# A change to a kernel

A Trainium2 kernel in raw Bass for eight cores. Each change is traced through the code before it is run; then its result is given, and at the end why.

## The inputs

From the reference program:

~~~python
kernel_name = 'mk_xattn_ffn_d1_seqx_r4_00b82a'
~~~

The reference program's inputs, by name, type and shape, before any split over the cores:

~~~text
x: float32 [8, 100, 512]
ctx_2048: float32 [8, 361, 512]
L0_xattn_Wq: float32 [512, 512]
L0_xattn_Wk: float32 [512, 512]
L0_xattn_Wv: float32 [512, 512]
L0_ffn_gate_w: float32 [16, 512]
L0_ffn_w_gate: float32 [16, 352, 512]
L0_ffn_w_up: float32 [16, 352, 512]
L0_ffn_w_down: float32 [16, 512, 352]
~~~

## The kernel

This version passes the check below. Parts that the changes do not touch are left out, as marked.

~~~python
import math
from contextlib import ExitStack
import concourse.bass as bass
from concourse import mybir
F32 = mybir.dt.float32
F32R = mybir.dt.float32r
F16 = mybir.dt.float16
I32 = mybir.dt.int32
ALU = mybir.AluOpType
ACT = mybir.ActivationFunctionType
AX = mybir.AxisListType
CORES = 8
P = 128
CHUNK = 512
LN_EPS = 1e-5
RMS_EPS = 1e-6
TOP_K = 6
GUESS_SCALE = -0.5 * math.log(2.0) / 2 ** 23
GUESS_BIAS = 0.5 * math.log(2.0) * (127 - 0.043)
def xattn_moe_program(nc, x, ctx_t, w_kqv, gate_t, w_moe, eye, out):
    N, D = x.shape
    _, KT, M = ctx_t.shape
    E = gate_t.shape[2]
    UNITS = w_moe.shape[0]
    CHUNKS = UNITS // 3
    FE = CHUNKS * CHUNK // E
    FT = CHUNK // P
    H = 32
    HD = D // H
    HV = HD + 1
    MT = [(r, min(P, M - r)) for r in range(0, M, P)]
    MTS = len(MT)
    PAIRS = H // 2
    GH = 4
    QUAD = 32
    HG = H // GH
    STEP = [(g, t) for t in range(2) for g in range(2)] + [(2, 0), (2, 1)] + [(g, 2) for g in range(3)]
    STEP += [(g, t) for g in range(3, HG) for t in range(MTS)]
    STEPS = len(STEP)
    LAST_STEP = [STEP.index((g, MTS - 1)) for g in range(HG)]
    SB, PR = 3, 5
    OB, AB = 2, 3
    OUT_GROUPS = [range(0, 4), range(4, 6), range(6, 7), range(7, HG)]
    ITEMS = [("k", 0), ("q", 0), ("k", 1), ("k", 2)]
    ROWS = [N if kind == "q" else MT[t][1] for kind, t in ITEMS]
    CASES = [(0, 0), (0, 1), (1, 0)]
    RAW, RAW_LATER = 7, 2
    RAW_ALL = RAW + RAW_LATER
    FIRST_LATER = 10
    SLOT_ORDER = [2, 3, 0, 1, 4, 5]
    SLOTS = len(SLOT_ORDER)
    SLOT_K, SLOT_V = 0, 1
    HI_ON_DVE = (0, 1, 2)
    assert D == KT * P == CHUNK and MTS == 3 and UNITS * CHUNK == 3 * E * FE and FT == KT and GH * QUAD == P and HV <= QUAD
    order = []
    for j in range(CHUNKS):
        order += [(j, 0), (j, 1)] + ([(j - 1, 2)] if j else [])
    order.append((CHUNKS - 1, 2))
    unit_at = {unit: u for u, unit in enumerate(order)}
    with ExitStack() as ctx:
        def sem(name):
            return ctx.enter_context(nc.semaphore(name))
        def tensors(stack):
            return (lambda name, shape, dt=F32: stack.enter_context(nc.sbuf_tensor(name, shape, dt)),
                    lambda name, shape, dt=F32: stack.enter_context(nc.psum_tensor(name, shape, dt)))
        sb, _ = tensors(ctx)
        id32 = sb("id32", [P, P])
        id16 = sb("id16", [P, P], F16)
        gate_w = sb("gate_w", [P, KT, E])
# ... lines 70 to 73 left out
        h_parts = [sb("h_hi", [P, KT, N], F32R), sb("h_lo", [P, KT, N], F32R)]
        stats_h, mv_h, rstd_hb = sb("stats_h", [N, len(OUT_GROUPS), 6]), sb("mv_h", [N, 2]), sb("rstd_hb", [N, 2])
        top_l, top_s = sb("top_l", [N, 8]), sb("top_s", [N, 8])
        neg_m, pinv = sb("neg_m", [N, 1]), sb("pinv", [N, 2])
# ... lines 78 to 80 left out
        carrier = sb("carrier", [1, 1])
        raw = [sb(f"raw{i}", [P, KT, CHUNK]) for i in range(RAW)]
        parts = [[sb(f"w_hi{i}", [P, KT, CHUNK], F32R), sb(f"w_lo{i}", [P, KT, CHUNK], F32R)] for i in range(3)]
        staging = ExitStack()
        sb, _ = tensors(staging)
        w_k, w_q, w_v = [sb(f"w_{n}", [P, KT, D]) for n in "kqv"]
        staging.close()
        sb, _ = tensors(ctx)
        parts.append([sb("w_hi3", [P, KT, CHUNK], F32R), sb("w_lo3", [P, KT, CHUNK], F32R)])
        probs = [sb(f"probs{i}", [P, GH * N]) for i in range(PR)]
        lg, pexp, cw, rest = sb("lg", [N, E]), sb("pexp", [N, E]), sb("cw", [N, E]), sb("rest", [N, E + 2])
        proj_base, proj = nc.sbuf_base, ExitStack()
        sb, _ = tensors(proj)
# ... lines 94 to 99 left out
        stats_x, mv_x, rstd_xb = sb("stats_x", [N, 6]), sb("mv_x", [N, 2]), sb("rstd_xb", [N, 2])
        sq = [sb(f"sq{i}", [P, H, HV]) for i in range(2)]
        ms, guess, rinv = [sb(name, [P, len(ITEMS), H]) for name in ("ms", "guess", "rinv")]
        nt = [sb(f"nt{i}", [P, H]) for i in range(3)]
        proj_bytes = nc.sbuf_base - proj_base
        proj.close()
        sb, _ = tensors(ctx)
        parts += [[sb(f"w_hi{i}", [P, KT, CHUNK], F32R), sb(f"w_lo{i}", [P, KT, CHUNK], F32R)] for i in (4, 5)]
        att = ExitStack()
        sb, ps = tensors(att)
        sb("proj_left", [P, (proj_base + proj_bytes - nc.sbuf_base + 3) // 4])
        k_t = sb("k_t", [P, PAIRS, M], F16)
        q_blk = sb("q_blk", [P, PAIRS, 2 * N], F16)
        v_ext = sb("v_ext", [P, MTS, H * HV + QUAD - HV])
        o_t = [sb(f"o_t{i}", [P, N]) for i in range(2)]
        o_inv = sb("o_inv", [N, H])
        kq_bank = ps("kq_bank", [P, 4, 512])
        tr_bank = [ps(f"tr_bank{i}", [P, 8 * P], F16) for i in range(2)]
        v_bank = ps("v_bank", [P, 2, 512])
        att.close()
        banks = ExitStack()
        _, ps = tensors(banks)
        s_bank = ps("s_bank", [P, SB, 512])
        o_bank = ps("o_bank", [P, OB, 512])
        acc_bank = ps("acc_bank", [P, AB, 512])
        banks.close()
        sb, ps = tensors(ctx)
        raw += [sb(f"raw{i}", [P, KT, CHUNK]) for i in range(RAW, RAW_ALL)]
        a_parts = [[sb(f"a_hi{i}", [P, FT, N], F32R), sb(f"a_lo{i}", [P, FT, N], F32R)] for i in range(2)]
        silu_g = [sb(f"silu_g{i}", [N, CHUNK]) for i in range(2)]
        act = [sb(f"act{i}", [N, CHUNK]) for i in range(2)]
        tail = ExitStack()
        _, ps = tensors(tail)
        ps("later_g_bank", [P, 2, 512])
        ht_bank = ps("ht_bank", [P, 2, 512])
        tail.close()
        _, ps = tensors(ctx)
        g_bank = ps("g_bank", [P, 2, 512])
        u_bank = ps("u_bank", [P, 2, 512])
        y_bank = ps("y_bank", [P, 512])
        lg_bank = ps("lg_bank", [P, 512])
        at_bank = ps("at_bank", [P, 2, 512])
        eye_in, gate_in, x_in = sem("eye_in"), sem("gate_in"), sem("x_in")
        c_in, wk_in = [sem(f"c_in{k}") for k in range(KT)], [sem(f"wk_in{k}") for k in range(KT)]
        wq_in, wv_in = [sem(f"wq_in{k}") for k in range(KT)], [sem(f"wv_in{i}") for i in range(2)]
        raw_in = [sem(f"raw_in{i}") for i in range(RAW_ALL)]
        consts, id16_made, table_loaded = sem("consts"), sem("id16_made"), sem("table_loaded")
        bn_x, var_x, rstd_x, xn_made = sem("bn_x"), sem("var_x"), sem("rstd_x"), sem("xn_made")
        xt_done, xt_made = sem("xt_done"), sem("xt_made")
        kq_done, v_done = sem("kq_done"), sem("v_done")
        c_hi_made, c_lo_made, wk_hi_made, wk_lo_made = sem("c_hi_made"), sem("c_lo_made"), sem("wk_hi_made"), sem("wk_lo_made")
        wv_hi_made, wv_lo_made = sem("wv_hi_made"), sem("wv_lo_made")
        warm_made, sq_made, sums_made = sem("warm_made"), sem("sq_made"), sem("sums_made")
        guess_made, newton = sem("guess_made"), sem("newton")
        rinv_made, kn_made, p_hi_made, p_lo_made = sem("rinv_made"), sem("kn_made"), sem("p_hi_made"), sem("p_lo_made")
        tr_done, k_doubled = sem("tr_done"), sem("k_doubled")
        evacuated = [sem(f"evacuated{r}") for r in range(2)]
        v_copied, scores_done, probs_made, pv_done = sem("v_copied"), sem("scores_done"), sem("probs_made"), sem("pv_done")
        acc_copied, o_done = sem("acc_copied"), sem("o_done")
        o_inv_made, o_normed, x1_made = sem("o_inv_made"), sem("o_normed"), sem("x1_made")
        bn_h, var_h, rstd_h, hn_made = sem("bn_h"), sem("var_h"), sem("rstd_h"), sem("hn_made")
        ht_done, ht_made, h_hi_made, h_lo_made = sem("ht_done"), sem("ht_made"), sem("h_hi_made"), sem("h_lo_made")
        lg_done, lg_made, negm_made, pexp_made = sem("lg_done"), sem("lg_made"), sem("negm_made"), sem("pexp_made")
        gate_step, rest_made, cw_made = sem("gate_step"), sem("rest_made"), sem("cw_made")
        hi_made, hi_made_dve, lo_made = sem("hi_made"), sem("hi_made_dve"), sem("lo_made")
        g_done, u_done, d_done = sem("g_done"), sem("u_done"), sem("d_done")
        silu_made, act_made = sem("silu_made"), sem("act_made")
        at_done, a_hi_made, a_lo_made = sem("at_done"), sem("a_hi_made"), sem("a_lo_made")
        y_done, y_made, out_written = sem("y_done"), sem("y_made"), sem("out_written")
        block = ctx.enter_context(nc.Block())
        def wait(eng, semaphore, value):
            if value > 0:
                eng.wait_ge(semaphore, value)
        def carry_wait():
            nc.vector.memset(carrier[:, :], 0.0)
        def raw_index(u):
            if u < FIRST_LATER:
                return u % RAW
            n = (u - FIRST_LATER) % RAW_ALL
            return RAW + n if n < RAW_LATER else (FIRST_LATER + n - RAW_LATER) % RAW
        def raw_before(u):
            return max((n for n in range(u) if raw_index(n) == raw_index(u)), default=None)
        def wait_raw(eng, u):
            eng.wait_ge(raw_in[raw_index(u)], 16 * sum(raw_index(n) == raw_index(u) for n in range(u + 1)))
        def part(u, which):
            return parts[SLOT_ORDER[u % SLOTS]][which]
        def slot_free(eng, u):
            if u >= SLOTS:
                j, which = order[u - SLOTS]
                eng.wait_ge((g_done, u_done, d_done)[which], j + 1)
            elif SLOT_ORDER[u] in (SLOT_K, 3):
                eng.wait_ge(kq_done, len(ITEMS))
            elif SLOT_ORDER[u] == SLOT_V:
                eng.wait_ge(v_done, MTS)
            elif SLOT_ORDER[u] in (4, 5):
                eng.wait_ge(v_done, MTS)
                eng.wait_ge(tr_done, 2 * len(ITEMS))
        def turned(p, r):
            rows, src = ROWS[p], tr_bank[r][:, :].rearrange("p (a t) -> p a t", a=8)
            pairs = slice(8 * r, 8 * r + 8)
            if ITEMS[p][0] == "k":
                r0 = MT[ITEMS[p][1]][0]
                return [(k_t[:, pairs, r0:r0 + rows], src[:, :, 0:rows])]
            return [(q_blk[64 * h:64 * h + 64, pairs, h * N:(h + 1) * N], src[64 * h:64 * h + 64, :, 0:N]) for h in range(2)]
        def v_product(t):
            bank = v_bank[:, t, :] if t < 2 else kq_bank[:, len(ITEMS) - 1, :]
            return bank[0:MT[t][1], :]
        def hi_count(u):
            return sum((n in HI_ON_DVE) == (u in HI_ON_DVE) for n in range(u + 1))
        def last_y(i):
            return (lg_bank[0:N, 0:D // 2], g_bank[0:N, CHUNKS % 2, 0:D // 2])[i]
        def segments(j):
            cuts = sorted({0, CHUNK} | {e * FE - j * CHUNK for e in range(E) if 0 < e * FE - j * CHUNK < CHUNK})
            return [(a, b, (j * CHUNK + a) // FE) for a, b in zip(cuts, cuts[1:])]
        @block.sync
        def _(sp):
            for k in range(KT):
                sp.dma_start(c_t[:, k, :], ctx_t[:, k, :]).then_inc(c_in[k], 16)
                sp.dma_start(w_k[:, k, :], w_kqv[0][:, k, :]).then_inc(wk_in[k], 16)
                if k == 0:
                    sp.dma_start(x_in_sb[:, :], x).then_inc(x_in, 16)
                    sp.dma_start(id32[:, :], eye).then_inc(eye_in, 16)
            for k in range(KT):
                sp.dma_start(w_q[:, k, :], w_kqv[1][:, k, :]).then_inc(wq_in[k], 16)
            for i in range(2):
                ks = slice(i * KT // 2, (i + 1) * KT // 2)
                sp.dma_start(w_v[:, ks, :], w_kqv[2][:, ks, :]).then_inc(wv_in[i], 16)
            sp.dma_start(gate_w[:, :, :], gate_t).then_inc(gate_in, 16)
            for u, (j, which) in enumerate(order):
                i, before = raw_index(u), raw_before(u)
                if before is not None:
                    sp.wait_ge(lo_made, before + 1)
                elif i >= RAW:
                    sp.wait_ge(scores_done, STEPS)
                sp.dma_start(raw[i][:, :, :], w_moe[3 * j + which]).then_inc(raw_in[i], 16)
            for i in range(2):
                cols = slice(i * D // 2, (i + 1) * D // 2)
                sp.wait_ge(y_made, i + 1)
                sp.dma_start(out[:, cols], x1[:, cols]).then_inc(out_written, 16)
            sp.wait_ge(out_written, 2 * 16)
        @block.gpsimd
        def _(pool):
            nc.gpsimd.memset(minus_half[:, :], -0.5).then_inc(consts, 1)
            nc.gpsimd.memset(guess_bias[:, :], GUESS_BIAS).then_inc(consts, 1)
            nc.gpsimd.memset(ms[:, :, :], 1.0).then_inc(consts, 1)
            for i in range(2):
                nc.gpsimd.memset(sq[i][:, :, HD:HV], RMS_EPS).then_inc(consts, 1)
            pool.wait_ge(consts, 2)
            def layer_scale(rstd_b, var_made, scale_made):
                pool.wait_ge(var_made, 1)
                nc.gpsimd.tensor_tensor(rstd_b[:, 1:2], rstd_b[:, 0:1], minus_half[0:N, 0:1], ALU.pow).then_inc(scale_made, 1)
            layer_scale(rstd_xb, var_x, rstd_x)
            nc.gpsimd.memset(q_blk[:, :, :], 0.0).then_inc(consts, 1)
            nc.gpsimd.memset(v_ext[:, :, 0:H * HV].rearrange("p t (h v) -> p t h v", v=HV)[:, :, :, HD:HV], 1.0).then_inc(consts, 1)
            nc.gpsimd.memset(v_ext[:, :, H * HV:], 0.0).then_inc(consts, 1)
            nc.gpsimd.memset(sc_ext[:, E:E + 1], -1.0).then_inc(consts, 1)
            nc.gpsimd.memset(sc_ext[:, E + 1:E + 2], -2.0).then_inc(consts, 1)
            nc.gpsimd.memset(top_s[:, TOP_K:TOP_K + 1], -1.0).then_inc(consts, 1)
            nc.gpsimd.memset(top_s[:, TOP_K + 1:8], -2.0).then_inc(consts, 1)
            for p in range(len(ITEMS)):
                v, y, done = ms[:, p, :], guess[:, p, :], 7 * p
                pool.wait_ge(guess_made, p + 1)
                wait(pool, rinv_made, p)
                for k in range(2):
                    nc.gpsimd.tensor_tensor(nt[0][:, :], v, y, ALU.mult).then_inc(newton, 1)
                    pool.wait_ge(newton, done + 4 * k + 1)
                    nc.gpsimd.tensor_tensor(nt[1][:, :], nt[0][:, :], y, ALU.mult).then_inc(newton, 1)
                    pool.wait_ge(newton, done + 4 * k + 2)
                    nc.gpsimd.tensor_scalar(nt[0][:, :], nt[1][:, :], -0.5, 1.5, ALU.mult, ALU.add).then_inc(newton, 1)
                    pool.wait_ge(newton, done + 4 * k + 3)
                    if k == 0:
                        nc.gpsimd.tensor_tensor(nt[2][:, :], nt[0][:, :], y, ALU.mult).then_inc(newton, 1)
                        pool.wait_ge(newton, done + 4)
                        y = nt[2][:, :]
                    else:
                        nc.gpsimd.tensor_tensor(rinv[:, p, :], nt[0][:, :], y, ALU.mult).then_inc(rinv_made, 1)
            layer_scale(rstd_hb, var_h, rstd_h)
        CONSTS_SQ, CONSTS_Q, CONSTS_V, CONSTS_TOP = 5, 6, 8, 12
        @block.scalar
        def _(sc):
            sc.wait_ge(consts, 2)
            nc.scalar.activation(neg_m[:, :], guess_bias[0:N, :], ACT.Exp).then_inc(table_loaded, 1)
            sc.wait_ge(table_loaded, 1)
            def split_hi(u):
                wait_raw(sc, u)
                slot_free(sc, u)
                nc.scalar.activation(part(u, 0)[:, :, :], raw[raw_index(u)][:, :, :], ACT.Copy).then_inc(hi_made, 1)
            def squares(p):
                rows = ROWS[p]
                sc.wait_ge(kq_done, p + 1)
                wait(sc, sums_made, p - 1)
                if p == 0:
                    sc.wait_ge(consts, CONSTS_SQ)
                nc.scalar.activation(sq[p % 2][0:rows, :, 0:HD], kq_bank[0:rows, p, :].rearrange("p (h d) -> p h d", d=HD),
                                     ACT.Square, scale=float(HD) ** -0.5).then_inc(sq_made, 1)
            def rsqrt_guess(p):
                sc.wait_ge(sums_made, p + 1)
                nc.scalar.activation(guess[:, p, :], ms[:, p, :].bitcast(I32), ACT.Exp, scale=GUESS_SCALE,
                                     bias=guess_bias[:, :]).then_inc(guess_made, 1)
            def part_hi(p):
                rows, q = ROWS[p], ITEMS[p][0] == "q"
                sc.wait_ge(kn_made, p + 1)
                src = kn[p % 2][0:rows, :].rearrange("p (h d) -> p h d", d=HD)
                if q:
                    dst, src = q_stack[:, :, 0:2, :], src.unsqueeze(2).broadcast_to([rows, H, 2, HD])
                else:
                    if ITEMS[p][1] == 2:
                        sc.wait_ge(tr_done, 2)
                    dst = k_stack[ITEMS[p][1] % 2][0:rows, :, 0, :]
                nc.scalar.activation(dst, src, ACT.Copy).then_inc(p_hi_made, 1)
            def evacuate(p, r):
                sc.wait_ge(tr_done, 2 * p + r + 1)
                for dst, src in turned(p, r):
                    last = nc.scalar.activation(dst, src, ACT.Copy)
                last.then_inc(evacuated[r], 1)
            def copy_v(t):
                rows = MT[t][1]
                sc.wait_ge(v_done, t + 1)
                nc.scalar.activation(v_ext[0:rows, t, 0:H * HV].rearrange("p (h v) -> p h v", v=HV)[:, :, 0:HD], v_product(t).rearrange("p (h d) -> p h d", d=HD),
                                     ACT.Copy).then_inc(v_copied, 1)
            def exps(s):
                rows = MT[STEP[s][1]][1]
                sc.wait_ge(scores_done, s + 1)
                if s == 0:
                    sc.wait_ge(wv_lo_made, 2)
                wait(sc, pv_done, s - PR + 1)
                nc.scalar.activation(probs[s % PR][0:rows, :], s_bank[0:rows, s % SB, 0:GH * N], ACT.Exp,
                                     scale=float(HD) ** -0.5).then_inc(probs_made, 1)
            def copy_acc(g):
                sc.wait_ge(pv_done, LAST_STEP[g] + 1)
                wait(sc, o_done, g - 1)
                nc.scalar.activation(o_t[g % 2][:, :], acc_bank[:, (g + 1) % AB, 0:N], ACT.Copy).then_inc(acc_copied, 1)
            def context_hi(i):
                ks = slice(i * KT // 2, (i + 1) * KT // 2)
                for k in range(i * KT // 2, (i + 1) * KT // 2):
                    sc.wait_ge(c_in[k], 16)
                nc.scalar.activation(c_parts[0][:, ks, :], c_t[:, ks, :], ACT.Copy).then_inc(c_hi_made, 1)
            def value_weights_hi(i):
                ks = slice(i * KT // 2, (i + 1) * KT // 2)
                sc.wait_ge(wv_in[i], 16)
                nc.scalar.activation(parts[SLOT_V][0][:, ks, :], w_v[:, ks, :], ACT.Copy).then_inc(wv_hi_made, 1)
            def key_weights_hi(i):
                ks = slice(i * KT // 2, (i + 1) * KT // 2)
                for k in range(i * KT // 2, (i + 1) * KT // 2):
                    sc.wait_ge(wk_in[k], 16)
                nc.scalar.activation(parts[SLOT_K][0][:, ks, :], w_k[:, ks, :], ACT.Copy).then_inc(wk_hi_made, 1)
            for i in range(2):
                context_hi(i)
# ... lines 348 to 362 left out
            part_hi(2)
            sc.wait_ge(consts, CONSTS_Q)
            evacuate(1, 1)
            copy_v(0)
            exps(0)
            part_hi(3)
            exps(1)
            copy_v(1)
            evacuate(2, 1)
            for s in range(2, STEPS):
                exps(s)
                if s == 7:
                    copy_v(2)
                for g in range(HG - 1):
                    if s == LAST_STEP[g] + (2 if g > 2 else 3):
                        copy_acc(g)
            copy_acc(HG - 1)
            split_hi(3)
            for i in range(2):
                sc.wait_ge(ht_done, i + 1)
                ks = slice(i * KT // 2, (i + 1) * KT // 2)
                nc.scalar.activation(h_parts[0][:, ks, :].rearrange("p k t -> p (k t)"), ht_bank[:, i, 0:KT // 2 * N],
                                     ACT.Copy).then_inc(h_hi_made, 1)
            for i in range(2):
                ks = slice(i * KT // 2, (i + 1) * KT // 2)
                sc.wait_ge(h_lo_made, i + 1)
                nc.scalar.activation(ht[:, ks, :].rearrange("p k t -> p (k t)"), ht_bank[:, i, 0:KT // 2 * N], ACT.Copy).then_inc(ht_made, 1)
            split_hi(4)
            sc.wait_ge(negm_made, 1)
            nc.scalar.activation(pexp[:, :], lg[:, :], ACT.Exp, bias=neg_m[:, :], accum_out=pinv[:, 0:1]).then_inc(pexp_made, 1)
            def act_hi(j):
                sc.wait_ge(at_done, j + 1)
                if j >= 2:
                    sc.wait_ge(d_done, j - 1)
                nc.scalar.activation(a_parts[j % 2][0][:, :, :].rearrange("p k t -> p (k t)"), at_bank[:, j % 2, 0:FT * N],
                                     ACT.Copy).then_inc(a_hi_made, 1)
            sc.wait_ge(rstd_h, 1)
            ahead = 5
            for j in range(CHUNKS):
                if j > 0:
                    act_hi(j - 1)
                sc.wait_ge(g_done, j + 1)
                wait(sc, act_made, j - 1)
                nc.scalar.activation(silu_g[j % 2][:, :], g_bank[0:N, j % 2, :], ACT.Silu, scale=rstd_hb[:, 1:2]).then_inc(silu_made, 1)
                mine = range(ahead, min(ahead + (3 if j > 0 else 2), UNITS))
                ahead = mine.stop
                for u in mine:
# ... lines 410 to 412 left out
        def _(dve):
            def split_hi(u):
                wait_raw(dve, u)
                slot_free(dve, u)
                nc.vector.tensor_copy(part(u, 0)[:, :, :], raw[raw_index(u)][:, :, :]).then_inc(hi_made_dve, 1)
            def split_lo(u):
                dve.wait_ge(hi_made_dve if u in HI_ON_DVE else hi_made, hi_count(u))
                nc.vector.tensor_tensor(part(u, 1)[:, :, :], raw[raw_index(u)][:, :, :], part(u, 0)[:, :, :].bitcast(F32),
                                        ALU.subtract).then_inc(lo_made, 1)
            def sums(p):
                rows = ROWS[p]
                dve.wait_ge(sq_made, p + 1)
                if p == 0:
                    dve.wait_ge(consts, CONSTS_SQ)
                nc.vector.tensor_reduce(ms[0:rows, p, :], sq[p % 2][0:rows, :, :], AX.X, ALU.add).then_inc(sums_made, 1)
            def normed(p):
                rows = ROWS[p]
                dve.wait_ge(rinv_made, p + 1)
                wait(dve, p_hi_made, p - 1)
                wait(dve, p_lo_made, p - 1)
                nc.vector.tensor_tensor(kn[p % 2][0:rows, :].rearrange("p (h d) -> p h d", d=HD),
                                        kq_bank[0:rows, p, :].rearrange("p (h d) -> p h d", d=HD),
                                        rinv[0:rows, p, :].unsqueeze(2).broadcast_to([rows, H, HD]), ALU.mult).then_inc(kn_made, 1)
            def part_lo(p):
# ... lines 437 to 439 left out
                if q:
                    lo, hi = q_stack[:, :, 2:4, :], q_stack[:, :, 0:2, :]
                    src = src.unsqueeze(2).broadcast_to([rows, H, 2, HD])
                else:
                    stack = k_stack[ITEMS[p][1] % 2]
                    lo, hi = stack[0:rows, :, 1, :], stack[0:rows, :, 0, :]
                nc.vector.tensor_tensor(lo, src, hi, ALU.subtract).then_inc(p_lo_made, 1)
                if not q:
                    dve.wait_ge(p_lo_made, p + 1)
                    nc.vector.tensor_copy(stack[0:rows, :, 2:4, :].rearrange("p h s d -> p h (s d)"),
                                          stack[0:rows, :, 0:2, :].rearrange("p h s d -> p h (s d)")).then_inc(k_doubled, 1)
            def evacuate(p, r):
                dve.wait_ge(tr_done, 2 * p + r + 1)
                for dst, src in turned(p, r):
                    last = nc.vector.tensor_copy(dst, src)
                last.then_inc(evacuated[r], 1)
            def outputs(b):
                groups = OUT_GROUPS[b]
                heads = slice(groups[0] * GH, (groups[-1] + 1) * GH)
                cols = slice(heads.start * HD, heads.stop * HD)
                dve.wait_ge(o_done, groups[-1] + 1)
                acc = o_bank[0:N, b % OB, 0:len(groups) * P].rearrange("p (h v) -> p h v", v=QUAD)
                nc.vector.reciprocal(o_inv[:, heads].unsqueeze(2), acc[:, :, HD:HV]).then_inc(o_inv_made, 1)
                dve.wait_ge(o_inv_made, b + 1)
                nc.vector.tensor_tensor(x1[:, cols].rearrange("p (h d) -> p h d", d=HD), acc[:, :, 0:HD],
                                        o_inv[:, heads].unsqueeze(2).broadcast_to([N, len(groups) * GH, HD]), ALU.mult).then_inc(o_normed, 1)
                dve.wait_ge(o_normed, b + 1)
                nc.vector.tensor_tensor(x1[:, cols], x1[:, cols], x_in_sb[:, cols], ALU.add).then_inc(x1_made, 1)
                dve.wait_ge(x1_made, b + 1)
                nc.vector.bn_stats(stats_h[:, b, :], x1[:, cols]).then_inc(bn_h, 1)
            def context_lo(i):
                ks = slice(i * KT // 2, (i + 1) * KT // 2)
                dve.wait_ge(c_hi_made, i + 1)
                nc.vector.tensor_tensor(c_parts[1][:, ks, :], c_t[:, ks, :], c_parts[0][:, ks, :].bitcast(F32),
                                        ALU.subtract).then_inc(c_lo_made, 1)
            def key_weights_lo(i):
                ks = slice(i * KT // 2, (i + 1) * KT // 2)
                dve.wait_ge(wk_hi_made, i + 1)
                nc.vector.tensor_tensor(parts[SLOT_K][1][:, ks, :], w_k[:, ks, :], parts[SLOT_K][0][:, ks, :].bitcast(F32),
                                        ALU.subtract).then_inc(wk_lo_made, 1)
            def value_weights_lo(i):
                ks = slice(i * KT // 2, (i + 1) * KT // 2)
                dve.wait_ge(wv_hi_made, i + 1)
                nc.vector.tensor_tensor(parts[SLOT_V][1][:, ks, :], w_v[:, ks, :], parts[SLOT_V][0][:, ks, :].bitcast(F32),
                                        ALU.subtract).then_inc(wv_lo_made, 1)
# ... lines 485 to 496 left out
            dve.wait_ge(eye_in, 16)
            nc.vector.tensor_copy(id16[:, :], id32[:, :]).then_inc(id16_made, 1)
            for i in range(2):
                context_lo(i)
# ... lines 501 to 514 left out
            normed(2)
            dve.wait_ge(consts, CONSTS_Q)
            evacuate(1, 0)
            part_lo(2)
# ... lines 519 to 529 left out
            for b in range(len(OUT_GROUPS)):
                outputs(b)
            dve.wait_ge(bn_h, len(OUT_GROUPS))
            carry_wait()
            nc.vector.bn_aggr(mv_h[:, :], stats_h[:, :, :].rearrange("p b s -> p (b s)")).then_inc(bn_h, 1)
            dve.wait_ge(bn_h, len(OUT_GROUPS) + 1)
            for i in range(2):
                cols = slice(i * D // 2, (i + 1) * D // 2)
# ... lines 538 to 555 left out
            dve.wait_ge(gate_step, 2)
            dve.wait_ge(consts, CONSTS_TOP)
            nc.vector.tensor_scalar(sc_ext[:, 0:E], pexp[:, :], pinv[:, 1:2], None, ALU.mult).then_inc(gate_step, 1)
            dve.wait_ge(gate_step, 3)
# ... lines 560 to 571 left out
            def act_lo(j):
                dve.wait_ge(a_hi_made, j + 1)
                a = a_parts[j % 2]
                nc.vector.tensor_tensor(a[1][:, :, :].rearrange("p k t -> p (k t)"), at_bank[:, j % 2, 0:FT * N],
                                        a[0][:, :, :].bitcast(F32).rearrange("p k t -> p (k t)"), ALU.subtract).then_inc(a_lo_made, 1)
            ahead = 4
            for j in range(CHUNKS):
# ... lines 579 to 586 left out
                dve.wait_ge(u_done, j + 1)
                wait(dve, at_done, j - 1)
                for a, b, e in segments(j):
                    last = nc.vector.scalar_tensor_tensor(act[j % 2][:, a:b], u_bank[0:N, j % 2, a:b], cw[:, e:e + 1],
# ... lines 591 to 596 left out
            nc.vector.tensor_tensor(x1[:, :], x1[:, :], y_bank[0:N, :], ALU.add).then_inc(x1_made, 1)
            dve.wait_ge(x1_made, len(OUT_GROUPS) + 1)
            for i in range(2):
                cols = slice(i * D // 2, (i + 1) * D // 2)
# ... lines 601 to 603 left out
        def _(pe):
            def project_q():
                pe.wait_ge(xt_made, 1)
                for k in range(KT):
                    pe.wait_ge(wq_in[k], 16)
                    last = nc.tensor.matmul(kq_bank[0:N, 1, :], xt[:, k, :], w_q[:, k, :], start=(k == 0), stop=(k == KT - 1))
                last.then_inc(kq_done, 1)
            def project_k(p, ks=range(KT)):
                r0, rows = MT[ITEMS[p][1]]
                for k in ks:
                    i = 2 * k // KT
                    if p == 0:
                        pe.wait_ge(c_in[k], 16)
                        pe.wait_ge(wk_in[k], 16)
                        last = nc.tensor.matmul(kq_bank[0:rows, p, :], c_t[:, k, r0:r0 + rows], w_k[:, k, :],
                                                start=(k == 0), stop=(k == KT - 1))
                    else:
                        pe.wait_ge(c_lo_made, i + 1)
                        pe.wait_ge(wk_lo_made, i + 1)
                        for n, (a, b) in enumerate(CASES):
                            last = nc.tensor.matmul(kq_bank[0:rows, p, :], c_parts[a][:, k, r0:r0 + rows], parts[SLOT_K][b][:, k, :],
                                                    start=(k == 0 and n == 0), stop=(k == KT - 1 and n == 2))
                if ks[-1] == KT - 1:
                    last.then_inc(kq_done, 1)
            def project_v(t, ks=range(KT)):
                r0, rows = MT[t]
                if t == 2:
                    pe.wait_ge(kn_made, len(ITEMS))
                for k in ks:
                    pe.wait_ge(wv_lo_made, 2 * k // KT + 1)
                    for n, (a, b) in enumerate(CASES):
                        last = nc.tensor.matmul(v_product(t), c_parts[a][:, k, r0:r0 + rows], parts[SLOT_V][b][:, k, :],
                                                start=(k == 0 and n == 0), stop=(k == KT - 1 and n == 2))
                if ks[-1] == KT - 1:
                    last.then_inc(v_done, 1)
            def stack_transposes(p):
                rows = ROWS[p]
                if ITEMS[p][0] == "q":
                    pe.wait_ge(p_lo_made, p + 1)
                else:
                    pe.wait_ge(k_doubled, ITEMS[p][1] + 1)
                for r in range(2):
                    wait(pe, evacuated[r], p)
                    for a in range(8):
                        h = 2 * (8 * r + a)
                        stack = q_stack if ITEMS[p][0] == "q" else k_stack[ITEMS[p][1] % 2]
                        pair = stack[0:rows, h:h + 2, :, :].rearrange("p h s d -> p (h s d)")
                        last = nc.tensor.transpose(tr_bank[r][:, a * P:a * P + rows], pair, id16[0:rows, 0:rows])
                    last.then_inc(tr_done, 1)
            def scores(s):
                g, t = STEP[s]
                r0, rows = MT[t]
                if s < SB:
                    pe.wait_ge(kn_made, s + 1)
                if g == 0:
                    for r in range(2):
                        pe.wait_ge(evacuated[r], t + 2)
                wait(pe, probs_made, s - SB + 1)
                for a in range(GH // 2):
                    pair = GH // 2 * g + a
                    last = nc.tensor.matmul(s_bank[0:rows, s % SB, a * 2 * N:(a + 1) * 2 * N], k_t[:, pair, r0:r0 + rows],
                                            q_blk[:, pair, :], start=True, stop=True)
                last.then_inc(scores_done, 1)
            def values(s):
                g, t = STEP[s]
                rows = MT[t][1]
                pe.wait_ge(probs_made, s + 1)
                if g < 2:
                    pe.wait_ge(v_copied, max(t, g) + 1)
                if t == 0:
                    wait(pe, acc_copied, g - AB + 1)
                for i in range(GH):
                    col = (g * GH + i) * HV
                    last = nc.tensor.matmul(acc_bank[i * QUAD:(i + 1) * QUAD, (g + 1) % AB, 0:N], v_ext[0:rows, t, col:col + QUAD],
                                            probs[s % PR][0:rows, i * N:(i + 1) * N], start=(t == 0), stop=(t == MTS - 1))
                last.then_inc(pv_done, 1)
            def turn(g):
                pe.wait_ge(acc_copied, g + 1)
                b = [g in groups for groups in OUT_GROUPS].index(True)
                wait(pe, o_normed, b - OB + 1)
                n = g - OUT_GROUPS[b][0]
                nc.tensor.transpose(o_bank[0:N, b % OB, n * P:(n + 1) * P], o_t[g % 2][:, :], id32[:, :]).then_inc(o_done, 1)
            def keep_warm(n):
                pe.wait_ge(warm_made, 1)
                for _ in range(n):
                    nc.tensor.matmul(at_bank[:, 1, :], warm[:, 0:P], warm[:, :], start=True, stop=True)
            keep_warm(7)
            project_k(0, range(2))
            pe.wait_ge(xn_made, 1)
            pe.wait_ge(eye_in, 16)
            for k in range(KT):
                last = nc.tensor.transpose(v_bank[:, 0, k * N:(k + 1) * N], xhat[:, k * P:(k + 1) * P], id32[0:N, 0:N])
            last.then_inc(xt_done, 1)
            project_k(0, range(2, KT))
# ... lines 698 to 704 left out
            project_v(1, range(KT - 1))
            pe.wait_ge(consts, CONSTS_V)
            scores(0)
            scores(1)
# ... lines 709 to 722 left out
            values(3)
            scores(8)
            values(4)
            values(5)
            scores(9)
            scores(10)
            values(6)
            scores(11)
            for s in range(7, STEPS):
                values(s)
                if 11 < s + SB < STEPS:
                    scores(s + SB)
                for g in range(HG - 1):
                    if s == LAST_STEP[g] + 2:
                        turn(g)
            turn(HG - 1)
            keep_warm(8)
            for i in range(2):
                pe.wait_ge(hn_made, i + 1)
                for n in range(KT // 2):
                    k = i * KT // 2 + n
                    last = nc.tensor.transpose(ht_bank[:, i, n * N:(n + 1) * N], xhat[:, k * P:(k + 1) * P], id32[0:N, 0:N])
                last.then_inc(ht_done, 1)
            def gate_logits():
                pe.wait_ge(ht_made, 2)
                pe.wait_ge(gate_in, 16)
                for k in range(KT):
                    last = nc.tensor.matmul(lg_bank[0:N, 0:E], ht[:, k, :], gate_w[:, k, :], start=(k == 0), stop=(k == KT - 1))
                last.then_inc(lg_done, 1)
            def hidden(j, which, bank, done):
                u = unit_at[(j, which)]
                pe.wait_ge(lo_made, u + 1)
                for i in range(2):
# ... lines 756 to 758 left out
                    for n, (a, b) in enumerate(CASES):
                        if (j, which) == (0, 0) and a == 1:
                            pe.wait_ge(h_lo_made, i + 1)
                        for k in ks:
                            last = nc.tensor.matmul(bank[0:N, j % 2, :], h_parts[a][:, k, :], part(u, b)[:, k, :],
                                                    start=(k == 0 and n == 0), stop=(k == KT - 1 and n == 2))
                    if (j, which) == (0, 0) and i == 0:
                        gate_logits()
                last.then_inc(done, 1)
            def act_transposes(j):
                pe.wait_ge(act_made, j + 1)
                wait(pe, a_lo_made, j - 1)
                for f in range(FT):
                    last = nc.tensor.transpose(at_bank[:, j % 2, f * N:(f + 1) * N], act[j % 2][:, f * P:(f + 1) * P], id32[0:N, 0:N])
                last.then_inc(at_done, 1)
            def down(j, fs=range(FT)):
                u = unit_at[(j, 2)]
                pe.wait_ge(lo_made, u + 1)
                pe.wait_ge(a_lo_made, j + 1)
                for f in fs:
                    for n, (a, b) in enumerate(CASES):
                        last = nc.tensor.matmul(y_bank[0:N, :], a_parts[j % 2][a][:, f, :], part(u, b)[:, f, :],
                                                start=(j == 0 and f == 0 and n == 0), stop=(j == CHUNKS - 2 and f == FT - 1 and n == 2))
                if fs[-1] == FT - 1:
                    last.then_inc(d_done, 1)
            pe.wait_ge(probs_made, STEPS)
            for j in range(CHUNKS):
                wait(pe, silu_made, j - 1)
                hidden(j, 0, g_bank, g_done)
                if j > 0:
                    act_transposes(j - 1)
                wait(pe, act_made, j - 1)
                hidden(j, 1, u_bank, u_done)
                if 0 < j < CHUNKS - 1:
# ... lines 793 to 806 left out
def kernel(x, ctx_2048, L0_xattn_Wq, L0_xattn_Wk, L0_xattn_Wv, L0_ffn_gate_w, L0_ffn_w_gate, L0_ffn_w_up, L0_ffn_w_down):
# ... lines 808 to 810 left out
    B, N, D = x.shape
    M = ctx_2048.shape[1]
    E, F, _ = L0_ffn_w_gate.shape
    KT, CHUNKS = D // P, E * F // CHUNK
    def k_major(w):
        return np.asarray(w).T.reshape(KT, P, -1).transpose(1, 0, 2)
# ... lines 817 to 819 left out
    def hidden_major(w):
        return np.asarray(w).reshape(CHUNKS, CHUNK, KT, P).transpose(0, 3, 2, 1)
# ... lines 822 to 828 left out
    aps = [nc.dram_tensor(name, a.shape, mybir.dt.from_np(a.dtype), kind="ExternalInput").ap() for name, a in ins[0].items()]
    out = nc.dram_tensor("out", (N, D), F32, kind="ExternalOutput").ap()
# ... lines 831 to 834 left out
~~~

## The check

Each version is built for the chip and then run in the instruction-level simulator with its race detector on. The run must end, and the outputs must be finite and agree with the reference within bounds. A version can fail by a data race, a semaphore race, a deadlock, NaN or inf, wrong values, a read of memory that it has not written, or a refusal by the build. The simulator fills memory that was never written with NaN and refuses most reads of bytes that still belong to an earlier tile.

## Change 1, to the kernel above

~~~diff
--- before.py
+++ after.py
@@ -32,14 +32,12 @@
     MTS = len(MT)
     PAIRS = H // 2
     GH = 4
-    QUAD = 32
     HG = H // GH
     STEP = [(g, t) for t in range(2) for g in range(2)] + [(2, 0), (2, 1)] + [(g, 2) for g in range(3)]
     STEP += [(g, t) for g in range(3, HG) for t in range(MTS)]
     STEPS = len(STEP)
     LAST_STEP = [STEP.index((g, MTS - 1)) for g in range(HG)]
     SB, PR = 3, 5
-    OB, AB = 2, 3
     OUT_GROUPS = [range(0, 4), range(4, 6), range(6, 7), range(7, HG)]
     ITEMS = [("k", 0), ("q", 0), ("k", 1), ("k", 2)]
     ROWS = [N if kind == "q" else MT[t][1] for kind, t in ITEMS]
@@ -51,7 +49,7 @@
     SLOTS = len(SLOT_ORDER)
     SLOT_K, SLOT_V = 0, 1
     HI_ON_DVE = (0, 1, 2)
-    assert D == KT * P == CHUNK and MTS == 3 and UNITS * CHUNK == 3 * E * FE and FT == KT and GH * QUAD == P and HV <= QUAD
+    assert D == KT * P == CHUNK and MTS == 3 and UNITS * CHUNK == 3 * E * FE and FT == KT and 4 * GH * HV <= CHUNK
     order = []
     for j in range(CHUNKS):
         order += [(j, 0), (j, 1)] + ([(j - 1, 2)] if j else [])
@@ -110,8 +108,7 @@
         sb("proj_left", [P, (proj_base + proj_bytes - nc.sbuf_base + 3) // 4])
         k_t = sb("k_t", [P, PAIRS, M], F16)
         q_blk = sb("q_blk", [P, PAIRS, 2 * N], F16)
-        v_ext = sb("v_ext", [P, MTS, H * HV + QUAD - HV])
-        o_t = [sb(f"o_t{i}", [P, N]) for i in range(2)]
+        v_ext = sb("v_ext", [P, MTS, H * HV])
         o_inv = sb("o_inv", [N, H])
         kq_bank = ps("kq_bank", [P, 4, 512])
         tr_bank = [ps(f"tr_bank{i}", [P, 8 * P], F16) for i in range(2)]
@@ -120,8 +117,9 @@
         banks = ExitStack()
         _, ps = tensors(banks)
         s_bank = ps("s_bank", [P, SB, 512])
-        o_bank = ps("o_bank", [P, OB, 512])
-        acc_bank = ps("acc_bank", [P, AB, 512])
+        o_last = ps("o_last", [P, 512])
+        ps("tr_left", [P, 512])
+        o_bank = ps("o_bank", [P, 3, 512])
         banks.close()
         sb, ps = tensors(ctx)
         raw += [sb(f"raw{i}", [P, KT, CHUNK]) for i in range(RAW, RAW_ALL)]
@@ -155,7 +153,6 @@
         tr_done, k_doubled = sem("tr_done"), sem("k_doubled")
         evacuated = [sem(f"evacuated{r}") for r in range(2)]
         v_copied, scores_done, probs_made, pv_done = sem("v_copied"), sem("scores_done"), sem("probs_made"), sem("pv_done")
-        acc_copied, o_done = sem("acc_copied"), sem("o_done")
         o_inv_made, o_normed, x1_made = sem("o_inv_made"), sem("o_normed"), sem("x1_made")
         bn_h, var_h, rstd_h, hn_made = sem("bn_h"), sem("var_h"), sem("rstd_h"), sem("hn_made")
         ht_done, ht_made, h_hi_made, h_lo_made = sem("ht_done"), sem("ht_made"), sem("h_hi_made"), sem("h_lo_made")
@@ -204,6 +201,10 @@
         def v_product(t):
             bank = v_bank[:, t, :] if t < 2 else kq_bank[:, len(ITEMS) - 1, :]
             return bank[0:MT[t][1], :]
+        def out_group(g):
+            return [g in groups for groups in OUT_GROUPS].index(True)
+        def o_sums(b):
+            return (o_bank[0:N, 1, :], o_bank[0:N, 2, :], o_bank[0:N, 0, :], o_last[0:N, :])[b]
         def hi_count(u):
             return sum((n in HI_ON_DVE) == (u in HI_ON_DVE) for n in range(u + 1))
         def last_y(i):
@@ -251,7 +252,6 @@
             layer_scale(rstd_xb, var_x, rstd_x)
             nc.gpsimd.memset(q_blk[:, :, :], 0.0).then_inc(consts, 1)
             nc.gpsimd.memset(v_ext[:, :, 0:H * HV].rearrange("p t (h v) -> p t h v", v=HV)[:, :, :, HD:HV], 1.0).then_inc(consts, 1)
-            nc.gpsimd.memset(v_ext[:, :, H * HV:], 0.0).then_inc(consts, 1)
             nc.gpsimd.memset(sc_ext[:, E:E + 1], -1.0).then_inc(consts, 1)
             nc.gpsimd.memset(sc_ext[:, E + 1:E + 2], -2.0).then_inc(consts, 1)
             nc.gpsimd.memset(top_s[:, TOP_K:TOP_K + 1], -1.0).then_inc(consts, 1)
@@ -274,7 +274,7 @@
                     else:
                         nc.gpsimd.tensor_tensor(rinv[:, p, :], nt[0][:, :], y, ALU.mult).then_inc(rinv_made, 1)
             layer_scale(rstd_hb, var_h, rstd_h)
-        CONSTS_SQ, CONSTS_Q, CONSTS_V, CONSTS_TOP = 5, 6, 8, 12
+        CONSTS_SQ, CONSTS_Q, CONSTS_V, CONSTS_TOP = 5, 6, 7, 11
         @block.scalar
         def _(sc):
             sc.wait_ge(consts, 2)
@@ -325,10 +325,6 @@
                 wait(sc, pv_done, s - PR + 1)
                 nc.scalar.activation(probs[s % PR][0:rows, :], s_bank[0:rows, s % SB, 0:GH * N], ACT.Exp,
                                      scale=float(HD) ** -0.5).then_inc(probs_made, 1)
-            def copy_acc(g):
-                sc.wait_ge(pv_done, LAST_STEP[g] + 1)
-                wait(sc, o_done, g - 1)
-                nc.scalar.activation(o_t[g % 2][:, :], acc_bank[:, (g + 1) % AB, 0:N], ACT.Copy).then_inc(acc_copied, 1)
             def context_hi(i):
                 ks = slice(i * KT // 2, (i + 1) * KT // 2)
                 for k in range(i * KT // 2, (i + 1) * KT // 2):
@@ -373,10 +369,6 @@
                 exps(s)
                 if s == 7:
                     copy_v(2)
-                for g in range(HG - 1):
-                    if s == LAST_STEP[g] + (2 if g > 2 else 3):
-                        copy_acc(g)
-            copy_acc(HG - 1)
             split_hi(3)
             for i in range(2):
                 sc.wait_ge(ht_done, i + 1)
@@ -457,8 +449,8 @@
                 groups = OUT_GROUPS[b]
                 heads = slice(groups[0] * GH, (groups[-1] + 1) * GH)
                 cols = slice(heads.start * HD, heads.stop * HD)
-                dve.wait_ge(o_done, groups[-1] + 1)
-                acc = o_bank[0:N, b % OB, 0:len(groups) * P].rearrange("p (h v) -> p h v", v=QUAD)
+                dve.wait_ge(pv_done, LAST_STEP[groups[-1]] + 1)
+                acc = o_sums(b)[:, 0:(heads.stop - heads.start) * HV].rearrange("p (h v) -> p h v", v=HV)
                 nc.vector.reciprocal(o_inv[:, heads].unsqueeze(2), acc[:, :, HD:HV]).then_inc(o_inv_made, 1)
                 dve.wait_ge(o_inv_made, b + 1)
                 nc.vector.tensor_tensor(x1[:, cols].rearrange("p (h d) -> p h d", d=HD), acc[:, :, 0:HD],
@@ -667,22 +659,17 @@
             def values(s):
                 g, t = STEP[s]
                 rows = MT[t][1]
+                b = out_group(g)
+                first = OUT_GROUPS[b][0]
                 pe.wait_ge(probs_made, s + 1)
                 if g < 2:
                     pe.wait_ge(v_copied, max(t, g) + 1)
-                if t == 0:
-                    wait(pe, acc_copied, g - AB + 1)
                 for i in range(GH):
-                    col = (g * GH + i) * HV
-                    last = nc.tensor.matmul(acc_bank[i * QUAD:(i + 1) * QUAD, (g + 1) % AB, 0:N], v_ext[0:rows, t, col:col + QUAD],
-                                            probs[s % PR][0:rows, i * N:(i + 1) * N], start=(t == 0), stop=(t == MTS - 1))
+                    col, at = (g * GH + i) * HV, ((g - first) * GH + i) * HV
+                    last = nc.tensor.matmul(o_sums(b)[:, at:at + HV], probs[s % PR][0:rows, i * N:(i + 1) * N],
+                                            v_ext[0:rows, t, col:col + HV], start=((g, t, i) == (first, 0, 0)),
+                                            stop=(t == MTS - 1), skip_group_check=True)
                 last.then_inc(pv_done, 1)
-            def turn(g):
-                pe.wait_ge(acc_copied, g + 1)
-                b = [g in groups for groups in OUT_GROUPS].index(True)
-                wait(pe, o_normed, b - OB + 1)
-                n = g - OUT_GROUPS[b][0]
-                nc.tensor.transpose(o_bank[0:N, b % OB, n * P:(n + 1) * P], o_t[g % 2][:, :], id32[:, :]).then_inc(o_done, 1)
             def keep_warm(n):
                 pe.wait_ge(warm_made, 1)
                 for _ in range(n):
@@ -732,10 +719,6 @@
                 values(s)
                 if 11 < s + SB < STEPS:
                     scores(s + SB)
-                for g in range(HG - 1):
-                    if s == LAST_STEP[g] + 2:
-                        turn(g)
-            turn(HG - 1)
             keep_warm(8)
             for i in range(2):
                 pe.wait_ge(hn_made, i + 1)
~~~

### Trace

1. The hunks in diff order.
   - `QUAD`, `OB`, `AB` removed; the assert now ends `4 * GH * HV <= CHUNK`.
   - `v_ext` loses its 15-column tail; the two `o_t` tiles go, so `o_inv` moves down in SBUF.
   - PSUM overlay: `s_bank` (3 banks), `o_last`, `tr_left`, `o_bank` (3) replace `s_bank`, `o_bank` (2), `acc_bank` (3).
   - Semaphores `acc_copied`, `o_done` removed.
   - Helpers `out_group` and `o_sums` added.
   - One Pool memset removed; `CONSTS_V` 8 to 7, `CONSTS_TOP` 12 to 11.
   - ScalarE `copy_acc` and its calls removed.
   - DVE `outputs` waits on `pv_done` and reads `o_sums(b)`.
   - PE `values` has its operands swapped and one start per bank; `turn` and its calls removed, the last one standing just before `keep_warm(8)`.

2. Shapes. H = 32 and D = 512 give HD = 16, HV = 17, HG = 8; the assert is 4·4·17 = 272 <= 512. Group b = 0 fills columns 0 to 271, b = 1 fills 136, b = 2 and b = 3 fill 68 each. For (g, i) = (3, 3), `at` = 15·17 = 255, ending at 272. `v_ext` has 544 columns; the last `col` is 31·17 = 527, ending at 544. The dropped tail is never addressed.

3. Constants. Pool increments: two scalars and `ms` make 3, two `sq` memsets 5, `q_blk` 6, `v_ext` 7, `sc_ext` 9, `top_s` 11. Those match 5, 6, 7, 11.

4. Bank map. In the first overlay, `kq_bank` is banks 0–3, the two `tr_bank` are 4 and 5 (8·128·2 bytes = 2 KiB each), `v_bank` is 6–7. The new overlay puts `s_bank` on 0–2, `o_last` on 3, `tr_left` on 4, `o_bank` on 5–7. Hence `o_sums(0)` is bank 6, `o_sums(1)` bank 7, `o_sums(2)` bank 5, `o_sums(3)` bank 3. The late layout is `g_bank` 0–1, `u_bank` 2–3, `y_bank` 4, `lg_bank` 5, `at_bank` 6–7; `ht_bank` is 2–3.

5. Does the single start per bank accumulate correctly? `start=((g, t, i) == (first, 0, 0))`. Steps run (0,0), (1,0), (0,1), (1,1), (2,0), (2,1), (0,2), (1,2), (2,2), then g = 3 to 7 in order. In bank 6 the first matmul is s = 0, i = 0, which clears the bits of the bank on the quadrants of rows 0:N. Head i = 1 finds its columns clear and overwrites; at t = 1 the bits are set and it adds. The Trainium skill's PSUM page states that idiom: `first_mm` on the first matmul of the bank and quadrant only, with disjoint columns. Group 3 at s = 9 finds clear columns too. Every output covers the same rows 0:N. Bank 7 starts at s = 12, bank 5 at s = 18, bank 3 at s = 21.

6. Operands. The stationary `probs[0:rows, i*N:(i+1)*N]` and the moving `v_ext[0:rows, t, col:col+17]` share partitions 0:rows and give N by 17, the shape of `o_sums(b)[:, at:at+HV]`. Both are fp32, and the output is fp32 in one bank. Column HD = 16 is the ones column, so it sums the probabilities, as `acc[:, :, HD:HV]` expects.

7. Are earlier occupants of these banks finished? Bank 6 held `v_product(0)`; s = 0 waits `v_copied` 1. Bank 7 held `v_product(1)`; s = 1 already waited for 2, long before s = 12. Bank 5 held `tr_bank[1]`; scores for (0, 2) wait `evacuated[r]` at 4, and values(6) needs that step's probabilities. Bank 3 held item 3 and `v_product(2)`; `project_v(2)` waits `kn_made` 4 and values(6) waits `v_copied` 3. All four takeovers are ordered.

8. `outputs` reads. `LAST_STEP` is 6, 7, 8, 11, 14, 17, 20, 23. The waits become `pv_done` 12, 18, 21, 24. On that value all matmuls of the group are complete, since the increment is on the last one and MATMULs complete in program order. While bank 6 is read, PE writes bank 7 and the score banks; bank 7 is read while PE writes 5 and 3. Within the value steps no bank is shared.

9. SBUF. `v_ext` starts where it did, so the later overlays reach it as before. `o_inv` now begins at the shorter end of `v_ext`. A `raw` DMA gated only by `scores_done` would have to cross `v_ext` to reach it, and `v_ext` is still read by the last values then. `a_parts`, `silu_g` and `act` are written after `rstd_h` or the gate results, which follow every `outputs`. No new overlap appears.

10. Removed blocks and their waits. `copy_acc` waited on `pv_done` and `o_done`, while `turn(g)` made PE wait `acc_copied` g + 1. The final `turn(HG - 1)` held PE until all eight accumulators had been copied out. What does PE do now after values(23)? It goes straight to `keep_warm(8)`: `pe.wait_ge(warm_made, 1)`, then eight `nc.tensor.matmul(at_bank[:, 1, :], warm[:, 0:P], warm[:, :], start=True, stop=True)`.

11. `at_bank[:, 1, :]` is bank 7 by step 4, all 512 columns and 128 partitions. Bank 7 is now `o_sums(1)`, heads 16 to 23. DVE reads it in `outputs(1)`: first `nc.vector.reciprocal(...)`, then the `tensor_tensor` multiply that increments `o_normed` to 2. Does PE wait for `o_normed` 2 before those matmuls? `warm_made` 1 was already required by `keep_warm(7)` at the start. Values 18 to 23 wait only on `probs_made`; scores 21 to 23 likewise. `exps` waits on `scores_done` and `pv_done`, never on DVE output work. So no chain runs from `outputs(1)` to `keep_warm(8)`. The first PE wait afterwards tied to DVE is `hn_made`, which stands behind the warm matmuls.

12. Could engine timing close it? DVE may start `outputs(1)` at `pv_done` 18, six value steps ahead of the warm matmuls, and often be done. That is elapsed time, not an ordering. The old code had it: bank 7 was `acc_bank[2]`, last read by `copy_acc(7)`, and `turn(7)` waited `acc_copied` 8. The PSUM page adds that PE writing and VectorE reading one bank and quadrant together is a collision, so the pair needs a semaphore.

13. Other late writers. `ht_bank` (banks 2, 3) is written after `hn_made`, hence after `outputs(3)`. `lg_bank` (bank 5) follows `ht_made`. The first `act_transposes` on banks 6–7 follow `act_made`. Those close.

14. Weighing. Arithmetic, accumulation flags, constants and bank takeovers hold. The DVE reads of bank 7 in `outputs(1)` and the PE writes of bank 7 in `keep_warm(8)` are unordered on every schedule, though values may come out right when DVE is early. A race detector that checks ordering should stop there; the forecast is a data race on that bank.

Verdict before the run: it fails with a data race (chance of passing: 10 in 100).

### Result

The version failed with a data race.

~~~text
PsumBankConflict: PSUM bank conflict (core 0): PE WRITE(at_bank) and the earlier DVE READ(o_bank) both use PSUM bank 7, partitions 0-31, and nothing orders them: the earlier instruction is DVE instruction #47 and engine PE is only synchronized with DVE instructions through #37.
Prior Instruction I-615 : DVE TensorTensor wait:S[o_inv_made]>=2 out=[dt.float32@x1_set+256:[[512, 100], [1, 128]]] in=[dt.float32@o_bank_set+1024:[[1536, 100], [17, 8], [1, 16]], dt.float32@o_inv_set+16:[[32, 100], [1, 8], [0, 16]]] op=AluOpType.mult  update:S[o_normed]++1
Current Instruction I-1228 :  PE Matmult wait:S[warm_made]>=1 out=[dt.float32@at_bank_set+512:[[1024, 128], [1, 512]]] in=[dt.float16@warm_set:[[512, 128], [1, 512]], dt.float16@warm_set:[[512, 128], [1, 128]]] start_tensor_calc=True stop_tensor_calc=True tile_size=(128, 128) tile_position=(0, 0) 
~~~

## Trying a fix

Step 11 found this fault. PE I-1228 is a `keep_warm(8)` matmul writing `at_bank`; DVE I-615, instruction #47, is the multiply of `outputs(1)` reading bank 7. PE knows DVE only through #37. A repair can supply `o_normed` 2 before the warm matmuls.

~~~diff
--- before.py
+++ after.py
@@ -720,4 +720,5 @@
                 if 11 < s + SB < STEPS:
                     scores(s + SB)
+            pe.wait_ge(o_normed, 2)
             keep_warm(8)
             for i in range(2):
~~~

The second `o_normed` increment belongs to the multiply that last reads bank 7, and that multiply waits for its reciprocal, so both reads precede the warm matmuls. `outputs(1)` needs only `pv_done` 18, issued before the new wait, so no cycle forms. The later increments 3 and 4 follow the counted ones in order. Banks 3, 5 and 6 are reused behind `hn_made` or later waits. What remains is a fault or wrong value hidden in lines left out. Chance of passing: 90 in 100.

The patched version passed the check.

The run confirms that waiting for `o_normed` 2 orders the reads of bank 7 before the warm matmuls, and the check found no second fault behind the first; the patched version was not run on a chip. The patch cures the fault and keeps the whole change. It gives up only the freedom of `keep_warm(8)` to start before the multiply of `outputs(1)` is done.

## Why change 1 failed

Two engines on one PSUM bank and quadrant need a semaphore between them, as the Trainium skill's PSUM page says. In the passing kernel that bank was `acc_bank[:, 2, :]`, and `turn(HG - 1)` waited for `acc_copied` 8 just before `keep_warm(8)`. The change removed that wait and put `o_sums(1)`, which DVE reads, on the same bank. On a chip an overlap would raise `PSUM_COLLISION`, and an early warm write would overwrite the sums; whether the timing overlaps was not run.

The trace in hindsight. The forecast was right. Steps 10 and 11 decided it: the removed waits, then the bank traced from `at_bank` to `o_sums(1)`. The result bears out step 12: an early DVE start does not count as order.

Step 7 holds, bank 3 included: values(6) is (0, 2), which waits for max(2, 0) + 1 = 3 in `v_copied`. Step 9, on SBUF, rested partly on left-out lines; the patched version leaves that layout as the change made it and passed in the simulator.

To carry over. When a change removes waits or moves PSUM tensors to other banks, list for each affected bank and quadrant the later accesses by another engine, reads as well as writes and filler matmuls such as `keep_warm` included. For each, find the wait or chain of waits that puts it after the earlier accesses.
